# A change to a kernel

A Trainium2 kernel in raw Bass. Each change is traced through the code before it is run; then its result is given, and at the end why.

## The inputs

From the reference program:

~~~python
kernel_name = 'mk_perceiver_d2_seqx_r8_b15bf7'
~~~

The reference program's inputs, by name, type and shape:

~~~text
x: float32 [1, 64, 128]
ctx_1024: float32 [1, 6272, 128]
L0_xattn_Wq: float32 [128, 128]
L0_xattn_bq: float32 [128]
L0_xattn_Wk: float32 [128, 128]
L0_xattn_bk: float32 [128]
L0_xattn_Wv: float32 [128, 128]
L0_xattn_bv: float32 [128]
L0_xattn_Wo: float32 [128, 128]
L0_xattn_bo: float32 [128]
L0_attn_Wq: float32 [16, 64, 128]
L0_attn_bq: float32 [16, 64]
L0_attn_Wk: float32 [16, 64, 128]
L0_attn_bk: float32 [16, 64]
L0_attn_Wv: float32 [16, 64, 128]
L0_attn_bv: float32 [16, 64]
L0_attn_proj: float32 [1024, 128]
L0_ffn_router_w: float32 [128, 8]
L0_ffn_w1: float32 [8, 128, 128]
L0_ffn_w2: float32 [8, 128, 128]
L0_ffn_shared_gate_up: float32 [128, 256]
L0_ffn_shared_down: float32 [128, 128]
L0_ffn_shared_gate_w: float32 [128, 1]
L1_xattn_Wq: float32 [128, 128]
L1_xattn_bq: float32 [128]
L1_xattn_Wk: float32 [128, 128]
L1_xattn_bk: float32 [128]
L1_xattn_Wv: float32 [128, 128]
L1_xattn_bv: float32 [128]
L1_xattn_Wp: float32 [128, 128]
L1_xattn_bp: float32 [128]
L1_xattn_q_gamma: float32 [8]
L1_xattn_q_beta: float32 [8]
L1_xattn_k_gamma: float32 [8]
L1_xattn_k_beta: float32 [8]
L1_attn_qkv_w: float32 [384, 128]
L1_attn_qkv_b: float32 [384]
L1_attn_proj_w: float32 [128, 128]
L1_attn_proj_b: float32 [128]
L1_ffn_gate_w: float32 [128, 32]
L1_ffn_shared_gate_w: float32 [128, 256]
L1_ffn_shared_up_w: float32 [128, 256]
L1_ffn_shared_down_w: float32 [256, 128]
L1_ffn_routed_gate_w: float32 [32, 128, 256]
L1_ffn_routed_up_w: float32 [32, 128, 256]
L1_ffn_routed_down_w: float32 [32, 256, 128]
~~~

## The kernel

This version passes the check below. Parts that the changes do not touch are left out, as marked.

~~~python
from contextlib import ExitStack
import numpy as np
import concourse.bass as bass
from concourse import mybir
F32 = mybir.dt.float32
F32R = mybir.dt.float32r
U32 = mybir.dt.uint32
ALU = mybir.AluOpType
ACT = mybir.ActivationFunctionType
AX = mybir.AxisListType.X
P = 128
T = 64
D = 128
S = 6272
H = 16
DH = D // H
NG = 4
HG = H // NG
GC = HG * DH
GQ = HG * T
NT = S // P
BT = 4
NB = -(-NT // BT)
CW = BT * P
AUG = DH + 1
SH = 16
SD = 64
NP_ = SH // 2
E0, E1 = 8, 32
F0, F1 = 128, 256
EW = 3 * F1
EPS = 1e-5
XSCALE = DH ** -0.5
QROWS = 3 * GC
COPIES = P // GC
KC = [(0, 2), (2, 4), (4, 7), (7, 10), (10, NB)]
CTX_PIECES = [0, 512, 1536, 3072, 4608, S]
KEYS_AHEAD = 6
KEY_COPIES = (0, 1, 0)
SHIFT_ROWS = (3, 7)
HALF = P // 2
STEPS_OF_GROUP = [[0]] + [[b, b + 1] for b in range(1, NB, 2)]
PROBS = 3
MAX_BANKS = (4, 5, 7)
ACC = 6
def pair_bank(k):
    return 4 + 2 * (k % 2)
def slots_of_group(g):
    if g + 1 == NG:
        return []
    out = [("max", g + 1, k) for k in range(2, NB)]
    out += [("max", g + 2, 0), ("max", g + 2, 1)] if g + 2 < NG else []
    return out + [("shift", g + 1, 0)]
EARLY_SLOTS = [("shift", 0, 0), ("max", 1, 0)]
SLOTS = EARLY_SLOTS + [("max", 1, 1)] + [slot for g in range(NG) for slot in slots_of_group(g)]
def slots_of_steps():
    out, at = [], len(EARLY_SLOTS)
    for n in range(NG * len(STEPS_OF_GROUP)):
        front, back = (0, 3) if n == 0 else (1, 1)
        out.append(([s for s in range(at, at + front) if s < len(SLOTS)],
                    [s for s in range(at + front, at + front + back) if s < len(SLOTS)]))
        at += front + back
    return out
STEP_SLOTS = slots_of_steps()
def uses(slots):
    return sum(2 if slot[0] == "max" else 1 for slot in slots)
MADE_OF_LAYER = NB + len(SLOTS)
READS_OF_LAYER = NB + uses(SLOTS)
def bank(s, p=0):
    return MAX_BANKS[(uses(SLOTS[:s]) + p) % 3]
def made(l, s):
    return l * MADE_OF_LAYER + NB + s
def reads_before(l, s):
    return l * READS_OF_LAYER + NB + uses(SLOTS[:s])
STEPS = 2 * (NB + 1)
DONE = {"out": 4, "ln1": 6, "qk": 10, "v": 14, "probs": 16, "z": 16, "ln2": 18, "ffn": 24, "h": STEPS, "ln3": STEPS}
ACT_DONE = {"ln1": 4, "v": 10, "exp": 10, "ln2": 16, "ffn": 18, "ln3": STEPS}
HI_DONE = {"scores": 3, "z": 5, "h": 9, "y": 11}
def v_schedule(c):
    done = [0, 0, 1, 1, 2, 2] + [2 + min(6, -(-2 * n // 3)) + max(0, 3 * (n - 8) // 4) for n in range(NB)] + [NB]
    at = c + KEYS_AHEAD
    return range(done[at - 1] if at else 0, done[at] if c + 1 < NB else NB)
def v_bank(l, c):
    return 2 + c % 2 if l == 0 else c % 4
def width(c):
    return min(CW, S - c * CW)
def tiles(i):
    return min(BT, NT - i * BT)
HE_CHUNKS = [(0, 2), (2, 8), (8, 16), (16, 24), (24, E1)]
FIRST = [("wk0", P, D), ("bk0", P, 1)]
EARLY = [("wv0", P, D), ("wq0x3", P, NG * QROWS), ("bq0x3", QROWS, NG), ("wo0", P, D)]
LATE = [("wqa", P, SH * SD), ("wka", P, SH * SD), ("wva", P, SH * SD), ("proja", P, NP_ * D),
        ("bqa", P, NP_), ("bka", P, NP_), ("bva", P, SH),
        ("w1", P, (E0 + 2) * F0), ("w2", P, E0 * D), ("sdown0", P, D), ("router0", P, E0 + 1)]
CONST = [("ident", P, P), ("avg", P, P), ("sel", P, 2 * AUG), ("fold", P, T), ("hmask", QROWS, HG),
         ("headmask", P, H), ("causal", P, T), ("iota", P, E1), ("cos", T, DH), ("sin", T, DH),
         ("qgb", QROWS, 2), ("kgb", P, 2), ("x", T, D)]
ROWS = [("bv0", T, D), ("bo0", T, D), ("bv1", T, D), ("bp1", T, D), ("bproj1", T, D), ("bqkv1", T, 3 * D)]
# ... lines 99 to 101 left out
PACKS = {"first": FIRST, "early": EARLY, "late": LATE, "const": CONST, "rows": ROWS, "small1": SMALL1, "raw1": RAW1, "tail1": TAIL1}
def words(pack):
    return sum(w for _, _, w in PACKS[pack])
NEAR = (3 * S - words("tail1")) // EW
assert (E1 - NEAR) * EW <= words("first") + words("early") + words("late")
def perceiver(nc, ctxT, packs, experts, out):
    with ExitStack() as ctx:
        def sb(name, shape, dt=F32):
            return ctx.enter_context(nc.sbuf_tensor(name, shape, dt))
        def sem(name):
            return ctx.enter_context(nc.semaphore(name))
        ps = ctx.enter_context(nc.psum_tensor("ps", [P, 8, 512], F32))
        arena = sb("arena", [P, 3 * S])
        ctx_sb, khi, klo = arena[:, 0:S], arena[:, S:2 * S], arena[:, 2 * S:3 * S]
        kst = sb("kst", [P, 2, S], F32R)
        qst = sb("qst", [P, NG, GQ], F32R)
# ... lines 118 to 124 left out
        wq1c = sb("wq1c", [P, D])
# ... lines 126 to 131 left out
        y = sb("y", [T, D])
        yT2 = sb("yT2", [P, 2 * T])
        attT = sb("attT", [P, T])
        avsb = sb("avsb", [P, GQ])
        eps_col = sb("eps_col", [P, 1])
        mx = sb("mx", [P, 2, NB])
        mneg = sb("mneg", [P, 2])
        mhl = sb("mhl", [P, 2, GC])
        st6 = sb("st6", [T, 6])
        mv = sb("mv", [T, 2])
        lnv = sb("lnv", [T, 1])
        rstd = sb("rstd", [T, 1])
        stat = sb("stat", [P, 4 * 16])
        idx8 = sb("idx8", [P, 8], U32)
        view = {}
# ... lines 147 to 155 left out
        ident = view["ident"]
# ... lines 157 to 165 left out
        SL = (E0 + 2) // 2
# ... lines 167 to 172 left out
        def expert(e):
            return arena[:, e * EW:(e + 1) * EW] if e < NEAR else w0[:, (e - NEAR) * EW:(e - NEAR + 1) * EW]
# ... lines 175 to 184 left out
        k_var = sem("k_var")
# ... lines 186 to 188 left out
        v_set = sem("v_set")
        q_ready = sem("q_ready")
        max_made = sem("max_made")
        max_read = sem("max_read")
        shift_cols = sem("shift_cols")
        shift_ready = sem("shift_ready")
        scores_done = sem("scores_done")
        exp_done = sem("exp_done")
# ... lines 197 to 200 left out
        act_step = sem("act_step")
# ... lines 202 to 208 left out
        def nth(tag):
            return int(tag[2:]) + 1
        def ev(name):
            if name not in once:
                once[name] = sem(name)
            return once[name]
        block = ctx.enter_context(nc.Block())
        @block.sync
        def _(sp):
            def load(pack):
                t, at = base[pack]
                rmax = max(r for _, r, _ in PACKS[pack])
                sp.dma_start(t[0:rmax, at:at + words(pack)], packs[pack][0:rmax, :]).then_inc(in_pack[pack], 16)
            def stack(l, g, k):
                G = NG * l + g
                b0, b1 = KC[k]
                a, b = b0 * CW, min(b1 * CW, S)
                sp.wait_ge(k_split, l * NB + min(b1, NB))
                if G >= 2:
                    sp.wait_ge(scores_done, NB * (G - 2) + b1)
                else:
                    sp.wait_ge(ones_set, G + 1)
                for c, low in enumerate(KEY_COPIES):
                    sp.dma_start(kst[c:P:COPIES, G % 2, a:b].bitcast(F32),
                                 (klo if low else khi)[g * GC:(g + 1) * GC, a:b]).then_inc(in_stack[G % 2][k], 16)
            def load_experts(i, e0, e1):
                t, at = (arena, e0 * EW) if e0 < NEAR else (w0, (e0 - NEAR) * EW)
                sp.dma_start(t[:, at:at + (e1 - e0) * EW], experts[:, e0 * EW:e1 * EW]).then_inc(in_exp[i], 16)
            def ctx_piece(i):
                a, b = CTX_PIECES[i], CTX_PIECES[i + 1]
                sp.dma_start(ctx_sb[:, a:b], ctxT[:, a:b]).then_inc(in_ctx[i], 16)
# ... lines 240 to 253 left out
            for g in (2, 3):
                for k in range(len(KC)):
                    stack(0, g, k)
            sp.wait_ge(ev("l1_weights"), 1)
            load("late")
            for g in range(2):
# ... lines 260 to 262 left out
            load_experts(1, NEAR, E1)
            sp.wait_ge(v_set, 2 * NB)
            first = S // EW
            load_experts(0, 0, first)
# ... lines 267 to 278 left out
        def _(pool):
# ... lines 280 to 286 left out
            pool.wait_ge(q_ready, 1)
            nc.gpsimd.memset(kst[:, 1, :].bitcast(F32), 1.0).then_inc(ones_set, 1)
            pool.wait_ge(ones_set, 2)
            pool.wait_ge(av_done, NG * NB)
# ... lines 291 to 301 left out
        def _(act):
            n = [0]
            def link(ins):
                n[0] += 1
                ins.then_inc(act_step, 1)
                act.wait_ge(act_step, n[0])
            act.dma_start(consts[:, :], packs["const"]).then_inc(in_pack["const"], 16)
            nc.scalar.preload_act_table_set("natural_log_exp_and_others")
            def v_out(l, c):
                k = tiles(c)
                act.wait_ge(v_proj, l * NB + c + 1)
                nc.scalar.activation(vaug[:, BT * c:BT * c + k, :, 0:DH],
                                     ps[:, v_bank(l, c), 0:k * D].rearrange("p (t h d) -> p t h d", t=k, h=H),
                                     ACT.Copy).then_inc(v_set, 1)
            def keys0(c):
                a, b = c * CW, c * CW + width(c)
                act.wait_ge(k_proj, c + 1)
                nc.scalar.activation(khi[:, a:b].bitcast(F32R), ps[:, c % 2, 0:width(c)], ACT.Identity,
                                     bias=view["bk0"]).then_inc(k_full, 1)
            key_step = [0]
            def keys_until(n):
                for step in range(key_step[0], n):
                    c = step // 2
                    if step % 2 == 0 and c < NB:
                        a, b = c * CW, c * CW + width(c)
                        act.wait_ge(k_proj, NB + c + 1)
                        nc.scalar.activation(klo[:, a:b], ps[:, c % 2, 0:width(c)], ACT.Identity, bias=bk1g[:, 0:1],
                                             scale=view["kgb"][:, 0:1])
                        nc.scalar.activation(khi[:, a:b], ps[:, c % 2, 0:width(c)], ACT.Square,
                                             bias=bk1c[:, 0:1]).then_inc(k_sq, 1)
                    if step % 2 and c >= 1:
                        v = (c - 1) % 2
                        a, b = (c - 1) * CW, (c - 1) * CW + width(c - 1)
                        act.wait_ge(k_var, c)
                        link(nc.scalar.activation(khi[:, a:b], ps[:, 2 + v, 0:b - a], ACT.Ln, bias=eps_col[:, 0:1]))
                        nc.scalar.activation(khi[:, a:b], khi[:, a:b], ACT.Exp, scale=-0.5).then_inc(k_rstd, 1)
                    key_step[0] = step + 1
            def exps(l):
                for g in range(NG):
                    for i in range(NB):
                        G = NG * l + g
                        B = G * NB + i
                        if B >= PROBS:
                            act.wait_ge(av_done, B - PROBS + 1)
                        act.wait_ge(scores_done, B + 1)
                        b0, w = 2 * (B % 2), tiles(i) * P
                        nc.scalar.activation(prob[:, B % PROBS, :].rearrange("p (u c) -> p u c", u=2)[:, :, 0:w],
                                             ps[:, b0:b0 + 2, 0:w], ACT.Exp, scale=XSCALE).then_inc(exp_done, 1)
            def norm_std(tag):
                act.wait_ge(ln_var, nth(tag))
                link(nc.scalar.activation(lnv[:, 0:1], mv[:, 1:2], ACT.Ln, bias=eps_col[0:T, 0:1]))
                nc.scalar.activation(rstd[:, 0:1], lnv[:, 0:1], ACT.Exp, scale=-0.5).then_inc(ln_std, 1)
            act.wait_ge(ev("eps_set"), 1)
            norm_std("ln0")
            act.wait_ge(in_pack["first"], 16)
            for c in range(-KEYS_AHEAD, NB):
                if c + KEYS_AHEAD < NB:
# ... lines 359 to 361 left out
            exps(0)
            act.wait_ge(ev("l1_weights"), 1)
            for s in range(2):
                for k in range(len(KC)):
# ... lines 366 to 389 left out
            v_out(1, 0)
            act.wait_ge(ev("q1_ps"), 1)
            nc.scalar.activation(q_n[:, 0:T], ps[:, 6, 0:T], ACT.Square, bias=bq1c[:, 0:1]).then_inc(ev("q1_sq"), 1)
            act.wait_ge(ev("q1_var"), 1)
            link(nc.scalar.activation(q_n[:, T:2 * T], ps[:, 6, T:2 * T], ACT.Ln, bias=eps_col[:, 0:1]))
            nc.scalar.activation(q_n[:, T:2 * T], q_n[:, T:2 * T], ACT.Exp, scale=-0.5).then_inc(ev("q1_std"), 1)
            for c in range(1, NB):
                v_out(1, c)
            exps(1)
            norm_std("ln4")
            act.wait_ge(ev("sa1_shifted"), 1)
            nc.scalar.activation(sa_s[:], sa_s[:], ACT.Exp, scale=DH ** -0.5).then_inc(ev("sa1_exp"), 1)
            act.wait_ge(ev("sa1_pT"), 2)
# ... lines 403 to 413 left out
        def _(dve):
            n = [0]
            def link(ins):
                n[0] += 1
                ins.then_inc(dve_step, 1)
                dve.wait_ge(dve_step, n[0])
            V = nc.vector
            def norm(tag, copies=1):
                link(V.bn_stats(st6[:, :], x))
                V.bn_aggr(mv[:, :], st6[:, :]).then_inc(ln_var, 1)
                dve.wait_ge(ln_var, nth(tag))
                dve.wait_ge(ln_std, nth(tag))
                V.tensor_scalar(y[:, :], x, mv[:, 0:1], rstd[:, 0:1], ALU.subtract, ALU.mult).then_inc(ln_y, 1)
                dve.wait_ge(ln_ps, nth(tag))
                V.tensor_copy(yT2[:, 0:copies * T].rearrange("p (c t) -> p c t", t=T),
                              ps[:, 7, 0:T].unsqueeze(1).to_broadcast([P, copies, T])).then_inc(ln_yT, 1)
            def stack_queries(rows):
                V.tensor_copy(q_b.bitcast(F32R), rows)
                link(V.tensor_scalar(q_a, rows, qsel[:, 2:3], None, ALU.mult))
                for h in range(HG):
                    r = slice(h * GC, (h + 1) * GC)
                    last = V.scalar_tensor_tensor(qst[r, :, h * T:(h + 1) * T], q_b[r, :].rearrange("p (g q) -> p g q", g=NG),
                                                  qsel[r, COPIES:COPIES + 1], q_a[r, :].rearrange("p (g q) -> p g q", g=NG),
                                                  ALU.mult, ALU.add)
                last.then_inc(q_ready, 1)
            def max_pair(l, k):
                dve.wait_ge(max_made, l * MADE_OF_LAYER + k + 1)
                V.tensor_reduce(mx[:, :, k], ps[:, pair_bank(k):pair_bank(k) + 2, 0:width(k)], AX, ALU.max).then_inc(max_read, 1)
            def max_slot(l, s):
                kind, g, k = SLOTS[s]
                dve.wait_ge(max_made, made(l, s) + 1)
                if kind == "max":
                    for p in range(2):
                        V.reduce_max(mx[:, p, k:k + 1], ps[:, bank(s, p), 0:width(k)], AX).then_inc(max_read, 1)
                    if k == NB - 1:
                        shift(reads_before(l, s) + 2)
                    return
                for p in range(2):
                    r, c = slice(p * HALF, p * HALF + GC), slice(p * P, (p + 1) * P)
                    V.tensor_tensor(qst[r, g, c], ps[r, bank(s), 0:P], qst[r, g, c].bitcast(F32),
                                    ALU.add).then_inc(shift_ready, 1)
                dve.wait_ge(shift_ready, 2 * (NG * l + g + 1))
                dve.sem_inc(max_read, 1)
            def shift(reads):
                dve.wait_ge(max_read, reads)
                link(V.tensor_reduce(mneg[:, :], mx[:, :, :], AX, ALU.max))
                link(V.tensor_scalar(mneg[:, :], mneg[:, :], -1.0, None, ALU.mult))
                hi, lo = (mhl[:, :, r] for r in SHIFT_ROWS)
                link(V.tensor_copy(hi.bitcast(F32R), mneg[:, :]))
                V.tensor_tensor(lo.bitcast(F32R), mneg[:, :], hi, ALU.subtract).then_inc(shift_cols, 1)
            def copy_acc(G):
                dve.wait_ge(av_done, NB * (G + 1))
                if G >= 1:
                    dve.wait_ge(o_ready, G)
                V.tensor_copy(avsb[:, :], ps[:, ACC, 0:GQ]).then_inc(acc_copied, 1)
            key_step = [0]
            def keys_until(n):
                for c in range(key_step[0], min(n, NB)):
                    a, b = c * CW, c * CW + width(c)
                    dve.wait_ge(k_scaled, c + 1)
                    V.tensor_scalar(khi[:, a:b].bitcast(F32R), klo[:, a:b], view["kgb"][:, 1:2], None,
                                    ALU.add).then_inc(k_full, 1)
                    dve.wait_ge(k_full, NB + c + 1)
                    V.scalar_tensor_tensor(klo[:, a:b], klo[:, a:b], view["kgb"][:, 1:2], khi[:, a:b],
                                           ALU.add, ALU.subtract).then_inc(k_split, 1)
                    key_step[0] = c + 1
            def split(c):
                a, b = c * CW, c * CW + width(c)
                dve.wait_ge(k_full, c + 1)
                V.scalar_tensor_tensor(klo[:, a:b], ps[:, c % 2, 0:width(c)], view["bk0"], khi[:, a:b],
                                       ALU.add, ALU.subtract).then_inc(k_split, 1)
            def cross(l):
                G0 = NG * l
                for k in range(NB):
                    if l == 0 and k + KEYS_AHEAD < NB:
                        split(k + KEYS_AHEAD)
                    max_pair(l, k)
                shift(reads_before(l, 0))
                for s in range(len(EARLY_SLOTS)):
                    max_slot(l, s)
                for n, (front, back) in enumerate(STEP_SLOTS):
                    g, j = divmod(n, len(STEPS_OF_GROUP))
                    for s in front + back:
                        max_slot(l, s)
                    if j == 0 and g >= 1:
                        copy_acc(G0 + g - 1)
                    if l == 0 and g == NG - 1 and j == 1:
                        dve.wait_ge(ev("l1_wkps"), 1)
                        V.tensor_copy(wk1c[:, :], ps[:, 7, 0:D])
                        V.tensor_copy(bk1c[:, :], ps[:, 7, D:D + 1])
                        V.tensor_tensor(bk1g[:, :], ps[:, 7, D:D + 1], view["kgb"][:, 0:1], ALU.mult)
                        V.tensor_copy(bq1c[:, :], ps[:, 7, D + 1:D + 2])
                        V.tensor_copy(qgb1[0:QROWS, :], view["qgb"])
                        V.tensor_copy(qgb1[QROWS:P, :], ps[QROWS:P, 7, D + 2:D + 4]).then_inc(ev("l1_wk"), 1)
                        dve.wait_ge(ev("l1_wqps"), 1)
                        V.tensor_copy(wq1c[:, :], ps[:, 5, 0:D]).then_inc(ev("l1_weights"), 1)
                copy_acc(G0 + NG - 1)
            def cross_out(l, bv, bo, tag):
                dve.wait_ge(o_ready, NG * (l + 1))
                o = ps[0:T, ACC, GQ:GQ + H * AUG].rearrange("p (h a) -> p h a", a=AUG)
                link(V.reciprocal(stat[0:T, 0:H], o[:, :, DH]))
                att = y[:, :].rearrange("p (h a) -> p h a", a=DH)
                link(V.tensor_tensor(att, o[:, :, 0:DH], stat[0:T, 0:H].unsqueeze(2).to_broadcast([T, H, DH]), ALU.mult))
                V.tensor_tensor(y[:, :], y[:, :], bv, ALU.add).then_inc(ev(f"{tag}_att"), 1)
                link(V.tensor_tensor(x, x, bo, ALU.add))
                dve.wait_ge(ev(f"{tag}_attps"), 1)
                V.tensor_copy(attT[:, :], ps[:, 6, 0:T]).then_inc(ev(f"{tag}_attT"), 1)
                dve.wait_ge(ev(f"{tag}_proj"), 1)
                link(V.tensor_tensor(x, ps[0:T, 6, 128:256], x, ALU.add))
            def shifted_scores(tag):
                s3 = sa_s[:].rearrange("p (j k) -> p j k", k=T)
                scores3 = ps[:, 6, :].rearrange("p (j k) -> p j k", k=T)
                dve.wait_ge(ev(f"{tag}_scores"), 1)
                link(V.tensor_reduce(stat[:, 0:8], scores3, AX, ALU.max))
                V.tensor_tensor(s3, scores3, stat[:, 0:8].unsqueeze(2).to_broadcast([P, 8, T]),
                                ALU.subtract).then_inc(ev(f"{tag}_shifted"), 1)
            def turned(tag, half):
                dve.wait_ge(ev(f"{tag}_pT"), half + 1)
                V.tensor_copy(sa_pT[0:T, half * 512:(half + 1) * 512], ps[0:T, 4 + half, :]).then_inc(ev(f"{tag}_pTs"), 1)
# ... lines 533 to 539 left out
            V.tensor_copy(spread.rearrange("p (j c) -> p j c", c=COPIES),
                          q_n[:, 0:GC].unsqueeze(2).to_broadcast([P, GC, COPIES])).then_inc(ev("spread"), 1)
            link(V.tensor_tensor(qsel[:, COPIES:], qsel[:, 0:1], qsel[:, 1:2], ALU.add))
            link(V.tensor_tensor(qsel[:, COPIES:], qsel[:, COPIES:], qsel[:, 2:3], ALU.subtract))
            norm("ln0")
            dve.wait_ge(in_pack["first"], 16)
            split(0)
            dve.wait_ge(in_pack["early"], 16)
# ... lines 548 to 568 left out
            V.tensor_tensor(sa_k[:].rearrange("p (j q) -> p j q", q=T), ps[:, 5, :].rearrange("p (j q) -> p j q", q=T),
                            view["bka"].unsqueeze(2).to_broadcast([P, NP_, T]), ALU.add).then_inc(ev("sa0_qk"), 1)
            keys_until(HI_DONE["scores"])
            shifted_scores("sa0")
# ... lines 573 to 582 left out
            V.tensor_tensor(sa_k[:].rearrange("p (h q) -> p h q", h=SH), ps[:, 6, :].rearrange("p (h q) -> p h q", h=SH),
                            view["bva"].unsqueeze(2).to_broadcast([P, SH, T // 2]), ALU.add).then_inc(ev("sa0_zT"), 1)
            dve.wait_ge(ev("sa0_proj"), 1)
            link(V.scalar_tensor_tensor(x, ps[0:T, 7, 0:D], SD ** -0.5, x, ALU.mult, ALU.add))
# ... lines 587 to 590 left out
            link(V.max(stat[:, 24:32], lg))
            V.tensor_scalar(stat[:, 8:9], stat[:, 24:25], -1.0, None, ALU.mult).then_inc(ev("ffn0_negmax"), 1)
            link(V.max_index(idx8[:, :], stat[:, 24:32], lg))
            link(V.tensor_copy(stat[:, 32:34], idx8[:, 0:2]))
# ... lines 595 to 649 left out
            link(V.tensor_tensor(r2[:, :, half:DH], qk[:, :, 0:half],
                                 view["sin"][:, half:DH].unsqueeze(1).to_broadcast([T, 2 * H, half]), ALU.mult))
            V.tensor_tensor(s1_r[:, 0:2 * D], s1_r[:, 0:2 * D], s1_r[:, 2 * D:4 * D], ALU.add).then_inc(ev("sa1_rope"), 1)
            link(V.tensor_tensor(x, x, view["bproj1"], ALU.add))
            dve.wait_ge(ev("sa1_qkT"), 1)
# ... lines 655 to 662 left out
            V.tensor_tensor(s1_v[:, :, 0:DH], ps[0:T, 5, 0:D].rearrange("p (h a) -> p h a", a=DH),
                            view["bqkv1"][:, 2 * D:3 * D].rearrange("p (h a) -> p h a", a=DH),
                            ALU.add).then_inc(ev("sa1_vs"), 1)
            shifted_scores("sa1")
            turned("sa1", 0)
# ... lines 668 to 682 left out
            link(V.tensor_copy(lg, ps[0:T, 6, 0:E1]))
            V.max(stat[0:T, 0:8], lg).then_inc(ev("top1"), 1)
            dve.wait_ge(ev("top1"), 1)
            link(V.max_index(idx8[0:T, :], stat[0:T, 0:8], lg))
# ... lines 687 to 693 left out
            link(V.tensor_scalar(stat[0:T, 10:11], stat[0:T, 8:9], 0.5, 0.5, ALU.mult, ALU.add))
            V.tensor_scalar(stat[0:T, 11:12], stat[0:T, 10:11], 0.5, None, ALU.mult).then_inc(ev("top1_score"), 1)
            link(V.tensor_tensor(stat[0:T, 12:13], stat[0:T, 10:11], stat[0:T, 10:11], ALU.mult))
            dve.wait_ge(ev("shared_tanh"), 1)
# ... lines 698 to 701 left out
            EC = 8
# ... lines 703 to 724 left out
            dve.wait_ge(ev("ffn1_out"), 1)
            V.tensor_tensor(x, ps[0:T, 4, 0:D], x, ALU.add).then_inc(ev("out_ready"), 1)
        @block.tensor
        def _(pe):
            mm = nc.tensor.matmul
            def one(out_, lhsT, rhs, start=True, stop=True):
                return mm(out_, lhsT, rhs, start=start, stop=stop, skip_group_check=True)
            key_step = [0]
            def keys_until(n):
                for step in range(key_step[0], n):
                    c = step // 2
                    if step % 2 == 0 and c < NB:
                        key_chunk(1, c, wk1c[:, :])
                    if step % 2 and c >= 1:
                        var_chunk(c - 1)
                    key_step[0] = step + 1
            def yT_of(tag):
                pe.wait_ge(ln_y, nth(tag))
                nc.tensor.transpose(ps[:, 7, 0:T], y[:, :], ident[0:T, 0:T]).then_inc(ln_ps, 1)
                pe.wait_ge(ln_yT, nth(tag))
            def key_chunk(l, c, w):
                a, b = c * CW, c * CW + width(c)
                if l == 0:
                    for i in range(len(in_ctx)):
                        if CTX_PIECES[i] <= a < CTX_PIECES[i + 1]:
                            pe.wait_ge(in_ctx[i], 16)
                if c >= 2:
                    pe.wait_ge(k_split if l == 0 else k_sq, c - 1)
                one(ps[:, c % 2, 0:width(c)], w, ctx_sb[:, a:b]).then_inc(k_proj, 1)
            def var_chunk(c):
                a, b = c * CW, c * CW + width(c)
                pe.wait_ge(k_sq, c + 1)
                if c >= 2:
                    pe.wait_ge(k_rstd, c - 1)
                one(ps[:, 2 + c % 2, 0:width(c)], view["avg"], khi[:, a:b]).then_inc(k_var, 1)
            def v_chunk(l, c, w):
                ring = 2 if l == 0 else 4
                if c >= ring:
                    pe.wait_ge(v_set, l * NB + c + 1 - ring)
                for t in range(tiles(c)):
                    a = (BT * c + t) * P
                    last = one(ps[:, v_bank(l, c), t * D:(t + 1) * D], ctx_sb[:, a:a + P], w)
                last.then_inc(v_proj, 1)
            def stack_there(G, k):
                for j, (b0, b1) in enumerate(KC):
                    if b0 == k:
                        pe.wait_ge(in_stack[G % 2][j], 48 * (G // 2 + 1))
            def half_scores(G, k, banks):
                a, b = k * CW, k * CW + width(k)
                for p in range(2):
                    r = slice(p * HALF, (p + 1) * HALF)
                    last = one(ps[:, banks[p], 0:width(k)], qst[r, G % NG, p * P:(p + 1) * P], kst[r, G % 2, a:b])
                last.then_inc(max_made, 1)
            def max_pair(l, k):
                stack_there(NG * l, k)
                if k >= 2:
                    pe.wait_ge(max_read, l * READS_OF_LAYER + k - 1)
                half_scores(NG * l, k, (pair_bank(k), pair_bank(k) + 1))
            def max_slot(l, s):
                kind, g, k = SLOTS[s]
                G = NG * l + g
                if kind == "max":
                    stack_there(G, k)
                    pe.wait_ge(max_read, reads_before(l, 0) + max(0, uses(SLOTS[:s]) - 1))
                    half_scores(G, k, (bank(s), bank(s, 1)))
                    return
                pe.wait_ge(shift_cols, G + 1)
                pe.wait_ge(max_read, reads_before(l, 0) + max(0, uses(SLOTS[:s]) - 2))
                for p in range(2):
                    last = one(ps[p * HALF:p * HALF + GC, bank(s), 0:P], mhl[:, p, :], ident)
                last.then_inc(max_made, 1)
            def scores(G, i):
                B = NB * G + i
                if i == 0:
                    pe.wait_ge(shift_ready, 2 * (G + 1))
                if B % (NG * NB) >= 2:
                    pe.wait_ge(exp_done, B - 1)
                for t in range(tiles(i)):
                    a = (BT * i + t) * P
                    for p in range(2):
                        r = slice(p * HALF, (p + 1) * HALF)
                        last = one(ps[:, 2 * (B % 2) + p, t * P:(t + 1) * P], kst[r, G % 2, a:a + P],
                                   qst[r, G % NG, p * P:(p + 1) * P])
                last.then_inc(scores_done, 1)
            def weighted(G, i):
                B = NB * G + i
                g = G % NG
                pe.wait_ge(exp_done, B + 1)
                if i == 0 and G >= 1:
                    pe.wait_ge(acc_copied, G)
                for p in range(2):
                    for t in range(tiles(i)):
                        h = HG * g + 2 * p
                        last = one(ps[32 * t:32 * t + 2 * AUG, ACC, p * P:(p + 1) * P],
                                   vaug[:, BT * i + t, h:h + 2, :].rearrange("p h a -> p (h a)"),
                                   prob[:, B % PROBS, p * BT * P + t * P:p * BT * P + (t + 1) * P],
                                   start=(i == 0 and p == 0), stop=(i == NB - 1))
                last.then_inc(av_done, 1)
            def gather(G):
                g = G % NG
                pe.wait_ge(acc_copied, G + 1)
                for h in range(HG):
                    c = GQ + (HG * g + h) * AUG
                    last = one(ps[0:T, ACC, c:c + AUG], avsb[:, h * T:(h + 1) * T],
                               view["sel"][:, (h % 2) * AUG:(h % 2 + 1) * AUG], start=False)
                last.then_inc(o_ready, 1)
            def cross(l):
                G0 = NG * l
                for s in range(len(EARLY_SLOTS)):
                    max_slot(l, s)
                before = []
                for n, (front, back) in enumerate(STEP_SLOTS):
                    g, j = divmod(n, len(STEPS_OF_GROUP))
                    here = [(G0 + g, i) for i in STEPS_OF_GROUP[j]]
                    for s in front:
                        max_slot(l, s)
                    for G, i in here:
                        scores(G, i)
                    for s in back:
                        max_slot(l, s)
                    for G, i in before:
                        weighted(G, i)
                    if j == 1 and g >= 1:
                        gather(G0 + g - 1)
                    if l == 0 and g == NG - 1 and j == 1:
                        pe.wait_ge(in_pack["raw1"], 16)
                        pe.wait_ge(max_read, READS_OF_LAYER)
                        one(ps[:, 7, 0:D], view["wk1"], view["cen"])
                        one(ps[:, 7, D:D + 1], view["cen"], view["bk1"])
                        for q in range(NG):
                            one(ps[q * GC:(q + 1) * GC, 7, D + 1:D + 2], view["cen"][0:QROWS, 0:GC], view["bq1x3"][:, q:q + 1])
                        one(ps[QROWS:P, 7, D + 2:D + 4], ident[0:QROWS, 0:GC], view["qgb"]).then_inc(ev("l1_wkps"), 1)
                        one(ps[:, 5, 0:D], view["wq1"], view["cen"]).then_inc(ev("l1_wqps"), 1)
                    before = here
                for G, i in before:
                    weighted(G, i)
                gather(G0 + NG - 1)
            def cross_out(w, tag):
                pe.wait_ge(ev(f"{tag}_att"), 1)
                nc.tensor.transpose(ps[:, 6, 0:T], y[:, :], ident[0:T, 0:T]).then_inc(ev(f"{tag}_attps"), 1)
                pe.wait_ge(ev(f"{tag}_attT"), 1)
                one(ps[0:T, 6, 128:256], attT[:, :], w).then_inc(ev(f"{tag}_proj"), 1)
            def causal_mask():
                one(ps[:, 6, :], ident, view["causal"].unsqueeze(1).to_broadcast([P, 8, T]), stop=False)
            def turn_probs(tag, ready, steps=0):
                pe.wait_ge(ev(ready), 1)
                for j in range(8):
                    last = nc.tensor.transpose(ps[0:T, 4 + j // 4, (j % 4) * P:(j % 4 + 1) * P], sa_s[:, j * T:(j + 1) * T], ident)
                    if j % 4 == 3:
                        last.then_inc(ev(f"{tag}_pT"), 1)
                keys_until(steps)
                pe.wait_ge(ev(f"{tag}_pTs"), 2)
            pe.wait_ge(in_pack["first"], 16)
            key_chunk(0, 0, view["wk0"])
            pe.wait_ge(in_pack["const"], 16)
# ... lines 880 to 895 left out
                if c == 0:
                    pe.wait_ge(q_ready, 1)
                if c >= 0:
                    max_pair(0, c)
                for v in v_schedule(c):
                    v_chunk(0, v, view["wv0"])
            pe.wait_ge(v_set, NB)
            pe.wait_ge(v_ones, 1)
            cross(0)
            keys_until(DONE["out"])
            cross_out(view["wo0"], "x0")
            keys_until(DONE["ln1"])
            yT_of("ln1")
            pe.wait_ge(in_pack["late"], 16)
            for w, bnk in (("wqa", 4), ("wka", 5)):
# ... lines 911 to 966 left out
            yT_of("ln3")
            one(ps[:, 6, 0:T], wq1c[:, :], yT[:, :]).then_inc(ev("q1_ps"), 1)
            pe.wait_ge(k_rstd, NB)
            v_chunk(1, 2, view["wv1"])
            pe.wait_ge(ev("q1_sq"), 1)
            one(ps[:, 6, T:2 * T], view["avg"], q_n[:, 0:T]).then_inc(ev("q1_var"), 1)
            v_chunk(1, 3, view["wv1"])
            pe.wait_ge(ev("q1_n"), 1)
            one(ps[:, 6, GQ:2 * GQ], spread[:, :], q_d).then_inc(ev("q1_rows"), 1)
            v_chunk(1, 4, view["wv1"])
            v_chunk(1, 5, view["wv1"])
            pe.wait_ge(q_ready, 2)
            for c in range(NB):
                max_pair(1, c)
                for v in range(6 + (NB - 8) * c // NB, 6 + (NB - 8) * (c + 1) // NB if c + 1 < NB else NB):
                    v_chunk(1, v, view["wv1"])
            pe.wait_ge(v_set, 2 * NB)
            cross(1)
            cross_out(view["wp1"], "x1")
            yT_of("ln4")
            pe.wait_ge(in_pack["tail1"], 16)
            one(ps[0:T, 4, 0:2 * D], yT[:, :], view["wqkv1"][:, 0:2 * D]).then_inc(ev("sa1_qkps"), 1)
            one(ps[0:T, 5, 0:D], yT[:, :], view["wqkv1"][:, 2 * D:3 * D]).then_inc(ev("sa1_vps"), 1)
            causal_mask()
            pe.wait_ge(ev("sa1_rope"), 1)
            for k in range(2):
                last = nc.tensor.transpose(ps[:, 7, k * T:(k + 1) * T], s1_r[:, k * D:(k + 1) * D], ident[0:T, 0:T])
            last.then_inc(ev("sa1_qkT"), 1)
            for hh in range(2):
                pe.wait_ge(ev("sa1_qk"), hh + 1)
                last = one(ps[64 * hh:64 * hh + 64, 6, :], attT[:, :], sa_q[:, hh * 512:(hh + 1) * 512], start=False)
            last.then_inc(ev("sa1_scores"), 1)
            turn_probs("sa1", "sa1_exp")
            pe.wait_ge(ev("sa1_vs"), 1)
            for h in range(H):
                hh, j = h // 8, h % 8
                u = 64 * (h % 2)
                last = one(ps[u:u + 64, 7, (h // 2) * AUG:(h // 2 + 1) * AUG], sa_pT[0:T, j * P + hh * T:j * P + hh * T + T],
                           s1_v[:, h, :])
            last.then_inc(ev("sa1_av"), 1)
            pe.wait_ge(ev("sa1_o"), 1)
            nc.tensor.transpose(ps[:, 6, 0:T], y[:, :], ident[0:T, 0:T]).then_inc(ev("sa1_oT"), 1)
            pe.wait_ge(ev("sa1_oTs"), 1)
            one(ps[0:T, 6, 128:256], attT[:, :], view["wproj1"]).then_inc(ev("sa1_proj"), 1)
            yT_of("ln5")
            one(ps[0:T, 6, 0:E1], yT[:, :], view["gate1"]).then_inc(ev("ffn1_logits"), 1)
            pe.wait_ge(ev("top1_index"), 1)
            one(ps[:, 7, 0:T], stat[0:T, 9:10].to_broadcast([T, P]), ident[0:T, 0:T]).then_inc(ev("index_row"), 1)
            for hh in range(2):
                last = one(ps[64 * hh:64 * hh + 64, 5, 0:F1], yT[:, :], view["sgu1"][:, hh * F1:(hh + 1) * F1])
            last.then_inc(ev("ffn1_shared"), 1)
            for s in in_exp:
                pe.wait_ge(s, 16)
# ... lines 1020 to 1047 left out
def _constants():
# ... lines 1049 to 1051 left out
    cen = np.eye(P, dtype=np.float32) - same
# ... lines 1053 to 1055 left out
    c["cen3"] = np.concatenate([np.tile(cen[:, g * GC:(g + 1) * GC], (1, 3)) for g in range(NG)], axis=1)
# ... lines 1057 to 1063 left out
    c["iota"] = np.tile(np.arange(E1, dtype=np.float32), (P, 1))
# ... lines 1065 to 1071 left out
def _blocks(w, n):
    return w.reshape(n, P, -1).transpose(1, 0, 2).reshape(P, -1)
def _layout(i):
    a = dict(_constants())
    rep = lambda v: np.broadcast_to(v[None, :], (T, v.shape[0]))
    g3 = lambda w: np.concatenate([np.tile(w[:, g * GC:(g + 1) * GC], (1, 3)) for g in range(NG)], axis=1)
    b3 = lambda b: np.tile(b.reshape(NG, GC).T, (3, 1))
# ... lines 1079 to 1085 left out
    a["bva"] = np.tile(i["L0_attn_bv"].T, (2, 1))
# ... lines 1087 to 1098 left out
    gb = np.stack([np.tile(i["L1_xattn_q_gamma"], H), np.tile(i["L1_xattn_q_beta"], H)], axis=1)
    a["qgb"] = gb[:QROWS]
    a["kgb"] = np.stack([np.tile(i["L1_xattn_k_gamma"], H), np.tile(i["L1_xattn_k_beta"], H)], axis=1)
# ... lines 1102 to 1108 left out
        at = 0
# ... lines 1110 to 1118 left out
def kernel(**inputs):
    import concourse.bacc as _bacc
    from concourse.bass_utils import run_bass_kernel_spmd as _run
    i = {k: np.asarray(v) for k, v in inputs.items()}
    ctxT, packs, experts = _layout(i)
    arrays = {"in_ctxT": ctxT, "in_experts": experts, **{"in_" + n: a for n, a in packs.items()}}
    nc = _bacc.Bacc("TRN2", target_bir_lowering=False, num_devices=1)
    aps = {n: nc.dram_tensor(n, a.shape, mybir.dt.from_np(a.dtype), kind="ExternalInput").ap() for n, a in arrays.items()}
    out = nc.dram_tensor("out", (T, D), F32, kind="ExternalOutput").ap()
    perceiver(nc, aps["in_ctxT"], {n: aps["in_" + n] for n in packs}, aps["in_experts"], out)
    r = _run(nc, [arrays], core_ids=[0])
    return r.results[0]["out"].reshape(1, T, D)
~~~

## The check

Each version is built for the chip and then run in the instruction-level simulator with its race detector on. The run must end, and the outputs must be finite and agree with the reference within bounds. A version can fail by a data race, a semaphore race, a deadlock, NaN or inf, wrong values, a read of memory that it has not written, or a refusal by the build. The simulator fills memory that was never written with NaN and refuses most reads of bytes that still belong to an earlier tile. The race detector takes semaphore waits and drains, with what follows from them, as order. Queue order serves between TensorE's matmuls and transposes, except in the row-tile case below; on another engine it does not order a compute instruction's write after an earlier compute instruction's read, whatever the distance. It also counts as data races, when nothing orders them, two engines on one PSUM bank and 32-partition quadrant, reads included; two matmuls from different row tiles of one tiling mode into one bank and quadrant; and two Pool instructions in which different Q7 cores both read or both write the same 16 partitions, the cores being counted from each operand's start partition. A wait on an engine's compute instruction covers its earlier compute instructions. Most reads of SBUF or PSUM bytes last written under another tensor's name are refused, padding included.

## Change 1, to the kernel above

~~~diff
--- before.py
+++ after.py
@@ -45,18 +45,20 @@
 ACC = 6
 def pair_bank(k):
     return 4 + 2 * (k % 2)
-def slots_of_group(g):
-    if g + 1 == NG:
-        return []
-    out = [("max", g + 1, k) for k in range(2, NB)]
-    out += [("max", g + 2, 0), ("max", g + 2, 1)] if g + 2 < NG else []
-    return out + [("shift", g + 1, 0)]
-EARLY_SLOTS = [("shift", 0, 0), ("max", 1, 0)]
-SLOTS = EARLY_SLOTS + [("max", 1, 1)] + [slot for g in range(NG) for slot in slots_of_group(g)]
+def slot_list():
+    out = [("shift", 0, 0)]
+    for g in range(1, NG):
+        out.append(("max", g, 0))
+        if g > 1:
+            out.append(("shift", g - 1, 0))
+        out += [("max", g, k) for k in range(1, NB)]
+    return out + [("shift", NG - 1, 0)]
+SLOTS = slot_list()
+EARLY_SLOTS = 2
 def slots_of_steps():
-    out, at = [], len(EARLY_SLOTS)
+    out, at = [], EARLY_SLOTS
     for n in range(NG * len(STEPS_OF_GROUP)):
-        front, back = (0, 3) if n == 0 else (1, 1)
+        front, back = (0, 2) if n == 0 else (1, 1)
         out.append(([s for s in range(at, at + front) if s < len(SLOTS)],
                     [s for s in range(at + front, at + front + back) if s < len(SLOTS)]))
         at += front + back
@@ -72,16 +74,25 @@
     return l * MADE_OF_LAYER + NB + s
 def reads_before(l, s):
     return l * READS_OF_LAYER + NB + uses(SLOTS[:s])
+def score_bank(B):
+    g, i = B // NB % NG, B % NB
+    first = B - i
+    return (2 * (first % 2), 2 - 2 * (first % 2), 4)[i % 3] if g + 1 == NG else 2 * (B % 2)
+def score_user(B):
+    return max((b for b in range(B - B % (NG * NB), B) if score_bank(b) == score_bank(B)), default=None)
 STEPS = 2 * (NB + 1)
 DONE = {"out": 4, "ln1": 6, "qk": 10, "v": 14, "probs": 16, "z": 16, "ln2": 18, "ffn": 24, "h": STEPS, "ln3": STEPS}
 ACT_DONE = {"ln1": 4, "v": 10, "exp": 10, "ln2": 16, "ffn": 18, "ln3": STEPS}
 HI_DONE = {"scores": 3, "z": 5, "h": 9, "y": 11}
 def v_schedule(c):
-    done = [0, 0, 1, 1, 2, 2] + [2 + min(6, -(-2 * n // 3)) + max(0, 3 * (n - 8) // 4) for n in range(NB)] + [NB]
+    done = [0, 0, 1, 1, 2, 2] + [2 + min(6, -(-2 * n // 3)) + max(0, 3 * (n - 8) // 4) for n in range(NB)] + [NB - LAST_V]
     at = c + KEYS_AHEAD
-    return range(done[at - 1] if at else 0, done[at] if c + 1 < NB else NB)
+    return range(done[at - 1] if at else 0, done[at] if c + 1 < NB else NB - LAST_V)
+LAST_V = 2
 def v_bank(l, c):
-    return 2 + c % 2 if l == 0 else c % 4
+    return 2 + c % 2 if l == 0 or c >= NB - LAST_V else 1 + c % 3
+def v_user(l, c):
+    return max((b for b in range(c) if v_bank(l, b) == v_bank(l, c)), default=None)
 def width(c):
     return min(CW, S - c * CW)
 def tiles(i):
@@ -135,7 +146,7 @@
         avsb = sb("avsb", [P, GQ])
         eps_col = sb("eps_col", [P, 1])
         mx = sb("mx", [P, 2, NB])
-        mneg = sb("mneg", [P, 2])
+        mtop = sb("mtop", [P, 2])
         mhl = sb("mhl", [P, 2, GC])
         st6 = sb("st6", [T, 6])
         mv = sb("mv", [T, 2])
@@ -344,9 +355,12 @@
                         if B >= PROBS:
                             act.wait_ge(av_done, B - PROBS + 1)
                         act.wait_ge(scores_done, B + 1)
-                        b0, w = 2 * (B % 2), tiles(i) * P
+                        b0, w = score_bank(B), tiles(i) * P
                         nc.scalar.activation(prob[:, B % PROBS, :].rearrange("p (u c) -> p u c", u=2)[:, :, 0:w],
                                              ps[:, b0:b0 + 2, 0:w], ACT.Exp, scale=XSCALE).then_inc(exp_done, 1)
+                        if g == 0 and i == 0:
+                            for v in range(NB - LAST_V, NB):
+                                v_out(l, v)
             def norm_std(tag):
                 act.wait_ge(ln_var, nth(tag))
                 link(nc.scalar.activation(lnv[:, 0:1], mv[:, 1:2], ACT.Ln, bias=eps_col[0:T, 0:1]))
@@ -393,7 +407,7 @@
             act.wait_ge(ev("q1_var"), 1)
             link(nc.scalar.activation(q_n[:, T:2 * T], ps[:, 6, T:2 * T], ACT.Ln, bias=eps_col[:, 0:1]))
             nc.scalar.activation(q_n[:, T:2 * T], q_n[:, T:2 * T], ACT.Exp, scale=-0.5).then_inc(ev("q1_std"), 1)
-            for c in range(1, NB):
+            for c in range(1, NB - LAST_V):
                 v_out(1, c)
             exps(1)
             norm_std("ln4")
@@ -450,17 +464,16 @@
                     return
                 for p in range(2):
                     r, c = slice(p * HALF, p * HALF + GC), slice(p * P, (p + 1) * P)
-                    V.tensor_tensor(qst[r, g, c], ps[r, bank(s), 0:P], qst[r, g, c].bitcast(F32),
-                                    ALU.add).then_inc(shift_ready, 1)
+                    V.tensor_tensor(qst[r, g, c], qst[r, g, c].bitcast(F32), ps[r, bank(s), 0:P],
+                                    ALU.subtract).then_inc(shift_ready, 1)
                 dve.wait_ge(shift_ready, 2 * (NG * l + g + 1))
                 dve.sem_inc(max_read, 1)
             def shift(reads):
                 dve.wait_ge(max_read, reads)
-                link(V.tensor_reduce(mneg[:, :], mx[:, :, :], AX, ALU.max))
-                link(V.tensor_scalar(mneg[:, :], mneg[:, :], -1.0, None, ALU.mult))
+                link(V.tensor_reduce(mtop[:, :], mx[:, :, :], AX, ALU.max))
                 hi, lo = (mhl[:, :, r] for r in SHIFT_ROWS)
-                link(V.tensor_copy(hi.bitcast(F32R), mneg[:, :]))
-                V.tensor_tensor(lo.bitcast(F32R), mneg[:, :], hi, ALU.subtract).then_inc(shift_cols, 1)
+                link(V.tensor_copy(hi.bitcast(F32R), mtop[:, :]))
+                V.tensor_tensor(lo.bitcast(F32R), mtop[:, :], hi, ALU.subtract).then_inc(shift_cols, 1)
             def copy_acc(G):
                 dve.wait_ge(av_done, NB * (G + 1))
                 if G >= 1:
@@ -489,7 +502,7 @@
                         split(k + KEYS_AHEAD)
                     max_pair(l, k)
                 shift(reads_before(l, 0))
-                for s in range(len(EARLY_SLOTS)):
+                for s in range(EARLY_SLOTS):
                     max_slot(l, s)
                 for n, (front, back) in enumerate(STEP_SLOTS):
                     g, j = divmod(n, len(STEPS_OF_GROUP))
@@ -498,15 +511,14 @@
                     if j == 0 and g >= 1:
                         copy_acc(G0 + g - 1)
                     if l == 0 and g == NG - 1 and j == 1:
-                        dve.wait_ge(ev("l1_wkps"), 1)
+                        dve.wait_ge(ev("l1_ps"), 1)
                         V.tensor_copy(wk1c[:, :], ps[:, 7, 0:D])
                         V.tensor_copy(bk1c[:, :], ps[:, 7, D:D + 1])
                         V.tensor_tensor(bk1g[:, :], ps[:, 7, D:D + 1], view["kgb"][:, 0:1], ALU.mult)
                         V.tensor_copy(bq1c[:, :], ps[:, 7, D + 1:D + 2])
                         V.tensor_copy(qgb1[0:QROWS, :], view["qgb"])
                         V.tensor_copy(qgb1[QROWS:P, :], ps[QROWS:P, 7, D + 2:D + 4]).then_inc(ev("l1_wk"), 1)
-                        dve.wait_ge(ev("l1_wqps"), 1)
-                        V.tensor_copy(wq1c[:, :], ps[:, 5, 0:D]).then_inc(ev("l1_weights"), 1)
+                        V.tensor_copy(wq1c[:, :], ps[:, 7, D + 4:2 * D + 4]).then_inc(ev("l1_weights"), 1)
                 copy_acc(G0 + NG - 1)
             def cross_out(l, bv, bo, tag):
                 dve.wait_ge(o_ready, NG * (l + 1))
@@ -738,6 +750,9 @@
                     if step % 2 and c >= 1:
                         var_chunk(c - 1)
                     key_step[0] = step + 1
+            def keep_busy(n):
+                for _ in range(n):
+                    one(ps[:, 0, 0:2 * P], ident, view["sel"][:, 0:1].to_broadcast([P, 2 * P]))
             def yT_of(tag):
                 pe.wait_ge(ln_y, nth(tag))
                 nc.tensor.transpose(ps[:, 7, 0:T], y[:, :], ident[0:T, 0:T]).then_inc(ln_ps, 1)
@@ -758,9 +773,8 @@
                     pe.wait_ge(k_rstd, c - 1)
                 one(ps[:, 2 + c % 2, 0:width(c)], view["avg"], khi[:, a:b]).then_inc(k_var, 1)
             def v_chunk(l, c, w):
-                ring = 2 if l == 0 else 4
-                if c >= ring:
-                    pe.wait_ge(v_set, l * NB + c + 1 - ring)
+                if v_user(l, c) is not None:
+                    pe.wait_ge(v_set, l * NB + v_user(l, c) + 1)
                 for t in range(tiles(c)):
                     a = (BT * c + t) * P
                     last = one(ps[:, v_bank(l, c), t * D:(t + 1) * D], ctx_sb[:, a:a + P], w)
@@ -797,13 +811,19 @@
                 B = NB * G + i
                 if i == 0:
                     pe.wait_ge(shift_ready, 2 * (G + 1))
-                if B % (NG * NB) >= 2:
-                    pe.wait_ge(exp_done, B - 1)
+                if G % NG == 0 and i == 1:
+                    pe.wait_ge(v_set, (G // NG + 1) * NB)
+                if G % NG == 0 and i == 0:
+                    pe.wait_ge(v_set, G // NG * NB + NB - LAST_V)
+                elif G % NG == NG - 1 and i == 2:
+                    pe.wait_ge(max_read, (G // NG + 1) * READS_OF_LAYER)
+                elif score_user(B) is not None:
+                    pe.wait_ge(exp_done, score_user(B) + 1)
                 for t in range(tiles(i)):
                     a = (BT * i + t) * P
                     for p in range(2):
                         r = slice(p * HALF, (p + 1) * HALF)
-                        last = one(ps[:, 2 * (B % 2) + p, t * P:(t + 1) * P], kst[r, G % 2, a:a + P],
+                        last = one(ps[:, score_bank(B) + p, t * P:(t + 1) * P], kst[r, G % 2, a:a + P],
                                    qst[r, G % NG, p * P:(p + 1) * P])
                 last.then_inc(scores_done, 1)
             def weighted(G, i):
@@ -828,9 +848,9 @@
                     last = one(ps[0:T, ACC, c:c + AUG], avsb[:, h * T:(h + 1) * T],
                                view["sel"][:, (h % 2) * AUG:(h % 2 + 1) * AUG], start=False)
                 last.then_inc(o_ready, 1)
-            def cross(l):
+            def cross(l, wv):
                 G0 = NG * l
-                for s in range(len(EARLY_SLOTS)):
+                for s in range(EARLY_SLOTS):
                     max_slot(l, s)
                 before = []
                 for n, (front, back) in enumerate(STEP_SLOTS):
@@ -840,6 +860,9 @@
                         max_slot(l, s)
                     for G, i in here:
                         scores(G, i)
+                    if n == 0:
+                        for v in range(NB - LAST_V, NB):
+                            v_chunk(l, v, wv)
                     for s in back:
                         max_slot(l, s)
                     for G, i in before:
@@ -853,8 +876,8 @@
                         one(ps[:, 7, D:D + 1], view["cen"], view["bk1"])
                         for q in range(NG):
                             one(ps[q * GC:(q + 1) * GC, 7, D + 1:D + 2], view["cen"][0:QROWS, 0:GC], view["bq1x3"][:, q:q + 1])
-                        one(ps[QROWS:P, 7, D + 2:D + 4], ident[0:QROWS, 0:GC], view["qgb"]).then_inc(ev("l1_wkps"), 1)
-                        one(ps[:, 5, 0:D], view["wq1"], view["cen"]).then_inc(ev("l1_wqps"), 1)
+                        one(ps[QROWS:P, 7, D + 2:D + 4], ident[0:QROWS, 0:GC], view["qgb"])
+                        one(ps[:, 7, D + 4:2 * D + 4], view["wq1"], view["cen"]).then_inc(ev("l1_ps"), 1)
                     before = here
                 for G, i in before:
                     weighted(G, i)
@@ -899,9 +922,8 @@
                     max_pair(0, c)
                 for v in v_schedule(c):
                     v_chunk(0, v, view["wv0"])
-            pe.wait_ge(v_set, NB)
             pe.wait_ge(v_ones, 1)
-            cross(0)
+            cross(0, view["wv0"])
             keys_until(DONE["out"])
             cross_out(view["wo0"], "x0")
             keys_until(DONE["ln1"])
@@ -971,31 +993,39 @@
             pe.wait_ge(ev("q1_sq"), 1)
             one(ps[:, 6, T:2 * T], view["avg"], q_n[:, 0:T]).then_inc(ev("q1_var"), 1)
             v_chunk(1, 3, view["wv1"])
+            v_chunk(1, 4, view["wv1"])
             pe.wait_ge(ev("q1_n"), 1)
             one(ps[:, 6, GQ:2 * GQ], spread[:, :], q_d).then_inc(ev("q1_rows"), 1)
-            v_chunk(1, 4, view["wv1"])
             v_chunk(1, 5, view["wv1"])
+            v_chunk(1, 6, view["wv1"])
+            keep_busy(2)
             pe.wait_ge(q_ready, 2)
             for c in range(NB):
                 max_pair(1, c)
-                for v in range(6 + (NB - 8) * c // NB, 6 + (NB - 8) * (c + 1) // NB if c + 1 < NB else NB):
-                    v_chunk(1, v, view["wv1"])
-            pe.wait_ge(v_set, 2 * NB)
-            cross(1)
+                if c in (3, 7, 11, 12):
+                    v_chunk(1, 7 + (3, 7, 11, 12).index(c), view["wv1"])
+                else:
+                    keep_busy(1)
+            cross(1, view["wv1"])
+            keep_busy(2)
             cross_out(view["wp1"], "x1")
+            keep_busy(4)
             yT_of("ln4")
             pe.wait_ge(in_pack["tail1"], 16)
             one(ps[0:T, 4, 0:2 * D], yT[:, :], view["wqkv1"][:, 0:2 * D]).then_inc(ev("sa1_qkps"), 1)
             one(ps[0:T, 5, 0:D], yT[:, :], view["wqkv1"][:, 2 * D:3 * D]).then_inc(ev("sa1_vps"), 1)
             causal_mask()
+            keep_busy(2)
             pe.wait_ge(ev("sa1_rope"), 1)
             for k in range(2):
                 last = nc.tensor.transpose(ps[:, 7, k * T:(k + 1) * T], s1_r[:, k * D:(k + 1) * D], ident[0:T, 0:T])
             last.then_inc(ev("sa1_qkT"), 1)
+            keep_busy(2)
             for hh in range(2):
                 pe.wait_ge(ev("sa1_qk"), hh + 1)
                 last = one(ps[64 * hh:64 * hh + 64, 6, :], attT[:, :], sa_q[:, hh * 512:(hh + 1) * 512], start=False)
             last.then_inc(ev("sa1_scores"), 1)
+            keep_busy(4)
             turn_probs("sa1", "sa1_exp")
             pe.wait_ge(ev("sa1_vs"), 1)
             for h in range(H):
@@ -1004,12 +1034,15 @@
                 last = one(ps[u:u + 64, 7, (h // 2) * AUG:(h // 2 + 1) * AUG], sa_pT[0:T, j * P + hh * T:j * P + hh * T + T],
                            s1_v[:, h, :])
             last.then_inc(ev("sa1_av"), 1)
+            keep_busy(1)
             pe.wait_ge(ev("sa1_o"), 1)
             nc.tensor.transpose(ps[:, 6, 0:T], y[:, :], ident[0:T, 0:T]).then_inc(ev("sa1_oT"), 1)
             pe.wait_ge(ev("sa1_oTs"), 1)
             one(ps[0:T, 6, 128:256], attT[:, :], view["wproj1"]).then_inc(ev("sa1_proj"), 1)
+            keep_busy(4)
             yT_of("ln5")
             one(ps[0:T, 6, 0:E1], yT[:, :], view["gate1"]).then_inc(ev("ffn1_logits"), 1)
+            keep_busy(2)
             pe.wait_ge(ev("top1_index"), 1)
             one(ps[:, 7, 0:T], stat[0:T, 9:10].to_broadcast([T, P]), ident[0:T, 0:T]).then_inc(ev("index_row"), 1)
             for hh in range(2):
~~~

### Trace

1. The diff, in order.
- `slot_list` replaces the slot builder; `EARLY_SLOTS` becomes 2; step 0 takes two back slots.
- `score_bank`/`score_user`: the last group rings over banks 2/3, 0/1, 4/5.
- `v_schedule` stops at NB-2. `v_bank(1,c)` becomes 1+c%3, with chunks 11 and 12 in banks 3 and 2; `v_user` is new.
- `mneg` becomes `mtop`, and the shift is subtracted.
- ACT: exps read `score_bank`; v_out 11 and 12 follow the first exp.
- DVE: `l1_ps` replaces two semaphores; wq1c comes from bank 7.
- PE: `keep_busy` on bank 0, new waits in `v_chunk` and `scores`, late v chunks in `cross`, reordered layer-1 v chunks, and the `v_set` waits before both crosses are dropped.

2. Slot counts. NB=13, so there are 39 max and 4 shift slots: 43, as before. Uses are 82, READS_OF_LAYER is 95 and MADE_OF_LAYER is 56. Indices: shift0=0, max(1,0..12)=1..13, max(2,0)=14, shift1=15, max(2,1..12)=16..27, max(3,0)=28, shift2=29, shift3=42. Step n≥1 holds slots 2n+2 and 2n+3. Shift1 falls at n=6, shift2 at n=13 and shift3 at n=20, each before its group's scores at 7, 14 and 21. No slot is lost.

3. Is kst ready for the early max slots? max(2,0) at n=6 needs stack(0,2,0), which waits `scores_done` 2, met at n=1. max(3,0) at n=13 needs scores_done 15, met at n=8. No cycle arises.

4. Are mx and mhl overwritten too soon? max(2,0) writes mx column 0 after `link(V.tensor_reduce(mtop...` has been waited on. mhl is rewritten at max(g+1,12), long after DVE waited for the shift slot's `max_made`. Closed.

5. Signs and operands. qst minus (hi+lo) of the maximum equals the old sum with the negated maximum. The operation has one PSUM input and one SBUF input, which the Trainium skill's PSUM page allows. mtop is written before it is read.

6. Max bank ring. A max slot with u uses before it writes uses u and u+1; their previous holders are u-3 and u-2, and the wait is u-1 reads. A shift waits u-2. Both suffice. Shift0 uses bank 4 and max(1,0) uses 5 and 7.

7. Score banks in the last group. first=39 or 91, both odd, so i%3 gives 2, 0, 4. B=39 has user 37 (bank 2) and waits exp_done 38; B=40 has user 38. i=2 enters banks 4/5 after `max_read` reaches READS_OF_LAYER, so every max and shift read is done. i=5 waits on i=2's exp. The old wq matmul in bank 5 has moved to bank 7 columns 132..259, within 512. DVE waits `l1_ps`, incremented by the last of those matmuls.

8. Layer-0 v chunks. done[17]=10, so c=12 gives range(10,11), and chunks 0..10 run in the schedule. Scores (0,0) use banks 0/1 and wait v_set 11. v11 (bank 3) waits v_set 10 and v12 (bank 2) waits 11. ACT does exp 0, then v_out 11 and 12; scores (0,1) wait v_set 13. The first weighted comes later, so vaug is complete. No deadlock.

9. Layer-1 v chunks after the q path. v3: bank 1, user 0, v_set 14. v4: bank 2, user 1, v_set 15, met because ACT runs v_out(1,1) after q1_std, whose q1_var PE issued earlier. v5 waits 16 and v6 waits 17. Loop indices 3, 7, 11 and 12 give v7..v10, and ACT's range(1,11) matches. v11 has user 8, v12 has user 10. Scores (4,0) on banks 0/1 wait v_set 24, covering v9 in bank 1. The SP expert load still waits 2*NB.

10. keep_busy. It writes bank 0 columns 0..255 from `ident` and `sel`, both in the const pack. Before q_ready 2, bank 0 last held key chunk 12, read by ACT before `k_sq` 13, which var_chunk(12) waited for. After cross(1), all exps are covered by weighted's `exp_done` waits. The causal group sits in bank 6, so no zero region is shared. Closed.

11. What of layer-1 v chunks 0 and 1? The printed PE lines start at `v_chunk(1, 2, view["wv1"])`, preceded by `pe.wait_ge(k_rstd, NB)`. ACT drains in order and `v_proj` counts all chunks, so v0 and v1 must be issued before `yT_of("ln3")`, in lines left out and unchanged.
Under the old map they used banks 0 and 1, the key_chunk banks, which var_chunk(12)'s wait `pe.wait_ge(k_sq, c + 1)` frees. Under the new map v0 uses bank 1 and v1 uses bank 2.
Bank 2 is the bank of var_chunk(12): `ps[:, 2 + c % 2, 0:width(c)]`, with 12%2=0. Its reader is ACT's `ACT.Ln` over `ps[:, 2 + v, 0:b - a]` at step 27, released by k_var 13.

12. Does anything hold v1 back from that Ln? `v_user(1,1)` looks only at v0, in bank 1, and returns None: no wait. var_chunk(12) itself waits only k_sq 13 and k_rstd 11. The wait for k_rstd 13 stands after v1, in front of chunk 2, which was formerly the first chunk to enter a variance bank. ACT reaches step 28 only at "ln3", while PE's DONE reaches 28 at "h". The ln3 handshake comes after v1 too. Queue order on PE does not order its write after ACT's read; the Trainium skill's PSUM page asks for semaphore guarding by bank and quadrant. An unseen wait in the omitted PE lines could close it; no printed line does.

13. Remaining places. Bank 7 wq reads are followed on DVE by copy_acc, whose acc_copied PE awaits in gather before later bank-7 writes. The removed v_set waits are replaced by those in `scores`.

14. Weighing. Slots, ring waits, signs and keep_busy all close. The one open access is v_chunk(1,1) writing bank 2 against ACT's Ln of the last variance chunk, with the only printed k_rstd 13 wait one chunk too late. The forecast is a data race there, with some doubt because the issuing line is left out.

Verdict before the run: it fails with a data race (chance of passing: 42 in 100).

### Result

The version failed with a data race.

~~~text
PsumBankConflict: PSUM bank conflict (core 0): PE WRITE(ps) and the earlier Activation READ(ps) both use PSUM bank 2, partitions 0-31, and nothing orders them: the earlier instruction is Activation instruction #141 and engine PE is only synchronized with Activation instructions through #138.
Prior Instruction I-660 : ACT Activation wait:S[k_var]>=13 out=[dt.float32@arena_set+12416:[[18816, 128], [1, 128]]] in=[dt.float32@ps_set+1024:[[4096, 128], [1, 128]], dt.float32@eps_col_set:[[1, 128], [1, 1]], 1, 0] func=ActivationFunctionType.Ln  update:S[act_step]++1
Current Instruction I-3094 :  PE Matmult out=[dt.float32@ps_set+1024:[[4096, 128], [1, 128]]] in=[dt.float32@small1_set:[[416, 128], [1, 128]], dt.float32@arena_set+512:[[18816, 128], [1, 128]]] start_tensor_calc=True stop_tensor_calc=True tile_size=(128, 128) tile_position=(0, 0) 
~~~

## Trying a fix

Steps 11 and 12 found this: I-3094 is `v_chunk(1, 1)`, writing `ps_set+1024` (bank 2) from `arena_set+512`, against I-660, the Ln released by `k_var` 13. PE covers Activation only through #138, not #141. Chunks 0 and 1 need banks free before that Ln; their former banks qualify without a stall.

~~~diff
--- before.py
+++ after.py
@@ -91,4 +91,6 @@
 LAST_V = 2
 def v_bank(l, c):
+    if l == 1 and c < 2:
+        return c
     return 2 + c % 2 if l == 0 or c >= NB - LAST_V else 1 + c % 3
 def v_user(l, c):
~~~

Chunks 0 and 1 return to banks 0 and 1, ordered there as before the change; bank 2 is first entered by chunk 4, behind `k_rstd` 13. Chunk 3 now waits `v_set` 15, which ACT reaches after `q1_var`, already issued. Chunk 6 waits 17, so `keep_busy` in bank 0 follows chunk 0's read. Scores still wait 24. The remaining risk is a second fault hidden behind this one. Chance of passing: 88 in 100.

The patched version passed the check.

The run confirms the bank choice under this check, not on a chip. It cures the fault: chunks 0 and 1 stay clear of the variance banks. The 1+c%3 ring is given up for these two chunks, and no wait is added. Free banks are not the only remedy, as the try's "need banks free before that Ln" suggests: `pe.wait_ge(k_rstd, NB)` before chunk 1 would also order the access; the lines that issue chunk 1 are left out, so the printed code does not show that this wait could be met there without a deadlock, and no run tried it. That the banks are "ordered there as before the change" rests on left-out lines. No run tested `keep_busy` alone.

## Why change 1 failed

The deciding rule is that two engines on one PSUM bank and quadrant need an order between them. It comes from the check and from the Trainium skill's PSUM page, which measures a TensorE write against a ScalarE read as `PSUM_COLLISION` with wrong reads. Before the change, `c % 4` kept chunks 0 and 1 out of the variance banks. The matmul can also overwrite the variance before Ln reads it, so a chip could be harmed (not run).

The trace in hindsight. Steps 11 and 12 decided it and hold. They rested on left-out lines for where chunk 1 is issued and whether a wait precedes it; the message settles that nothing orders it after the Ln. Recounted and agreeing: 43 slots, 82 uses, 95 reads, 56 made, scores users 37 and 38, layer-0 range(10,11), and layer-1 users 0, 1, 8 and 10 in the failing version. In the patched version chunk 3's user becomes 1 and chunk 4 has none; chunks 11 and 12 keep users 8 and 10, and scores keep `v_set` 24. The pass supports the closures of the other hunks under this check. No second fault showed.

To carry over. When a bank map is changed, find for each bank the first new user and the last reader of its previous phase, and check that the write is ordered after that read, by a wait on it or through other waits; a helper that looks back only at chunks of its own kind sees no other owner.
